# A change to a kernel

A Trainium2 kernel in raw Bass. Each change is traced through the code before it is run; then its result is given, and at the end why.

## The inputs

From the reference program:

~~~python
kernel_name = 'mk_perceiver_d2_seqx_r8_3d9806'
~~~

The reference program's inputs, by name, type and shape:

~~~text
x: float32 [32, 32, 128]
ctx_1024: float32 [32, 257, 128]
L0_attn_Wk: float32 [128, 128]
L0_attn_Wv: float32 [128, 128]
L0_attn_Wr: float32 [128, 128]
L0_attn_Wo: float32 [128, 128]
L0_attn_time_decay: float32 [128]
L0_attn_time_first: float32 [128]
L0_attn_time_mix_key: float32 [128]
L0_attn_time_mix_value: float32 [128]
L0_attn_time_mix_receptance: float32 [128]
L0_ffn_shared_up: float32 [512, 128]
L0_ffn_shared_gate: float32 [512, 128]
L0_ffn_shared_down: float32 [128, 512]
L0_ffn_routed_up: float32 [7, 512, 128]
L0_ffn_routed_gate: float32 [7, 512, 128]
L0_ffn_routed_down: float32 [7, 128, 512]
L0_ffn_router_w: float32 [7, 128]
L1_xattn_w1: float32 [128, 512]
L1_xattn_b1: float32 [512]
L1_xattn_w2: float32 [512, 128]
L1_xattn_b2: float32 [128]
L1_xattn_g1: float32 [128]
L1_xattn_beta1: float32 [128]
L1_xattn_g2: float32 [128]
L1_xattn_beta2: float32 [128]
L1_xattn_g3: float32 [128]
L1_xattn_beta3: float32 [128]
L1_attn_Wq: float32 [128, 128]
L1_attn_bq: float32 [128]
L1_attn_Wk: float32 [128, 128]
L1_attn_bk: float32 [128]
L1_attn_Wv: float32 [128, 128]
L1_attn_bv: float32 [128]
L1_attn_Wo: float32 [128, 128]
L1_attn_bo: float32 [128]
L1_attn_Whel: float32 [16, 64, 8]
L1_attn_bhel: float32 [16, 64]
L1_ffn_gate: float32 [128, 16]
L1_ffn_W1: float32 [16, 128, 256]
L1_ffn_b1: float32 [16, 256]
L1_ffn_W2: float32 [16, 256, 128]
L1_ffn_b2: float32 [16, 128]
~~~

## The kernel

This version passes the check below. Parts that the changes do not touch are left out, as marked.

~~~python
import math
from contextlib import ExitStack
import concourse.bass as bass
from concourse import mybir
F32 = mybir.dt.float32
F32R = mybir.dt.float32r
BF16 = mybir.dt.bfloat16
I32 = mybir.dt.int32
ALU = mybir.AluOpType
ACT = mybir.ActivationFunctionType
AX = mybir.AxisListType
P = 128
NSEQ, T, D = 32, 32, 128
NT = NSEQ * T // P
HT = NT // 2
HN = HT * P
SPT = P // T
SPH = SPT * HT
S = 257
EPS = 1e-5
NE0, FF0, TOP0 = 8, 512, 2
NE1, FF1, TOP1 = 16, 256, 3
FFD = 512
NH, HD, HP = 16, 8, 32
# ... lines 25 to 28 left out
VECS = [("tmk", 1), ("tmv", 1), ("tmr", 1), ("td", 1), ("tf", 1), ("db1", FFD // P), ("bqE", 2), ("bkE", 2), ("bqD", 4), ("bkD", 4),
        ("b1m", NE1 * FF1 // P)]
MATS = [("Wk", D), ("Wv", D), ("Wr", D), ("Wo", D), ("router", NE0 - 1), ("dw1", FFD), ("dw2", FFD),
# ... lines 32 to 36 left out
def offsets(table):
    at, out = 0, {}
# ... lines 39 to 42 left out
VEC_AT, VEC_W = offsets(VECS)
MAT_AT, MAT_W = offsets(MATS)
ROW_AT, ROW_W = offsets(ROWS)
CON_AT, CON_W = offsets(CONSTS)
def build(nc, d):
    with ExitStack() as ctx:
        def sb(name, shape, dt=F32):
            return ctx.enter_context(nc.sbuf_tensor(name, shape, dt))
        def sem(name):
            return ctx.enter_context(nc.semaphore(name))
        turn = [ctx.enter_context(nc.psum_tensor(f"turn{k}", [P, 512], F32)) for k in range(2)]
        pair = [ctx.enter_context(nc.psum_tensor(f"pair{k}", [P, 2, 512], F32)) for k in range(3)]
        bank = [turn[k][:, :] for k in range(2)] + [pair[k][:, j, :] for k in range(3) for j in range(2)]
        vec = sb("vec", [P, VEC_W])
        mat = sb("mat", [P, MAT_W])
# ... lines 58 to 65 left out
        Y = sb("Y", [P, NT, D])
        Y2b = sb("Y2b", [P, NT * D + 8])
        Y2 = Y2b[:, 0:NT * D].rearrange("p (t h) -> p t h", t=NT)
        YT = sb("YT", [P, NT * P])
        st = sb("st", [P, NT, 6])
        mv = sb("mv", [P, NT, 2])
        ve, ry, rt = sb("ve", [P, NT]), sb("ry", [P, NT]), sb("rt", [P, NT])
# ... lines 73 to 78 stand in the diff
        arena_r = sb("arena_r", [P, NSEQ * (S + 2 * D)], F32R)
        zT = arena[:, 0:NSEQ * S].rearrange("p (b s) -> p b s", s=S)
        z = arena[:, NSEQ * S:NSEQ * (S + 2 * D)].rearrange("p (b c h) -> p b c h", c=2, h=D)
        zkey = sb("zkey", [P, NT, D])
        pkey = sb("pkey", [P, NT])
        work = sb("work", [P, 18 * HN + 8])
        W0C, W1C = 3 * FF0, 2 * 2 * FF1
# ... lines 86 to 90 left out
        wraw = sb("wraw", [P, W0C])
        wh = [sb(f"wh{k}", [P, W0C], F32R) for k in range(2)]
        wl = [sb(f"wl{k}", [P, W0C], F32R) for k in range(2)]
        xch = [sb(f"xch{k}", [P, HN], F32R) for k in range(2)]
        xcl = [sb(f"xcl{k}", [P, HN], F32R) for k in range(2)]
        ph = [sb(f"ph{k}", [P, HN], F32R) for k in range(2)]
        pl = [sb(f"pl{k}", [P, HN], F32R) for k in range(2)]
        def slot(k, n=1):
            return work[:, k * HN:(k + n) * HN]
        def vcol(name, k=0, n=1):
            return vec[:, VEC_AT[name][0] + k:VEC_AT[name][0] + k + n]
        def mcol(name, k=0, n=None):
            a, w = MAT_AT[name]
            return mat[:, a + k:a + k + (w if n is None else n)]
        def rcol(name):
            return row[:, ROW_AT[name][0]:ROW_AT[name][0] + D]
        def ccol(name):
            return con[:, CON_AT[name][0]:CON_AT[name][0] + CON_AT[name][1]]
        def half(buf, h):
            return buf[:, h * HT:(h + 1) * HT, :].rearrange("p t h -> p (t h)")
        def yt(h):
            return YT[:, h * HN:(h + 1) * HN]
        def blk(ap, i):
            return ap[:, i * P:(i + 1) * P]
        ident = ccol("ident")
# ... lines 116 to 125 left out
        mix_w = lambda s, g: work[:, 13 * HN + (3 * s + g) * D:13 * HN + (3 * s + g + 1) * D]
        act_out = [slot(1), slot(2)]
        moe_copy = lambda h: slot(5 + h)
        g3f = work[0:3 * NE1, 7 * HN:9 * HN]
        sprob, spT, smask = (lambda h: slot(11 + h)), (lambda h: slot(13 + h)), (lambda h: slot(15 + h))
        hid = lambda h: slot(4 * h, 4)
# ... lines 132 to 140 stand in the diff
        oT = lambda h: slot(16)
        hsum, hm = (lambda u: hstat[:, 16 * (u % 2):16 * (u % 2) + 16]), hstat[:, 32:48]
# ... lines 143 to 160 stand in the diff
        zT_loaded, z_loaded = ([sem(f"{n}_loaded{t}") for t in range(NT)] for n in ("zT", "z"))
        rw_loaded = sem("rw_loaded")
        dve_step, act_step, pool_step = sem("dve_step"), sem("act_step"), sem("pool_step")
        const_ready = sem("const_ready")
        eps_ready, n_var, n_inv = sem("eps_ready"), sem("n_var"), sem("n_inv")
        tok_ready = sem("tok_ready")
        tr_done = sem("tr_done")
        feat_ready = sem("feat_ready")
        y_hi, y_lo, y_lo2 = sem("y_hi"), sem("y_lo"), sem("y_lo2")
        c_scores, c_max, c_probs, c_key, c_ptr, c_pT, c_out, c_x = (
            sem("c_" + n) for n in ("scores", "max", "probs", "key", "ptr", "pT", "out", "x"))
        k_turned, k_seq, k_spread, k_key = (sem("k_" + n) for n in ("turned", "seq", "spread", "key"))
        r_decay = sem("r_decay")
        r_omt, r_w, r_kvr, r_er, r_arg, r_relu, r_exp, r_rw, r_out = (
            sem("r_" + n) for n in ("omt", "w", "kvr", "er", "arg", "relu", "exp", "rw", "out"))
        m_logits, m_shift, m_exp, m_parts, m_gT, m_g3, m_gf = (
            sem("m_" + n) for n in ("logits", "shift", "exp", "parts", "gT", "g3", "gf"))
        LOGITS, MIXED_OUT = [bank[0], bank[6]], [bank[2], bank[6]]
# ... lines 179 to 187 stand in the diff
            "wload", "whi", "wsplit", "gbc", "xcm", "xch", "xcp", "gate", "mm", "act", "mul", "hi", "prod", "down",
            "copied", "back", "x")} for k in range(2)]
        stored = sem("stored")
# ... lines 191 to 201 left out
        WC = FF0
        WCH0, WCH1 = W0C // WC, W1C // WC
# ... lines 204 to 215 left out
        def _(sp):
            xv = d["x"].rearrange("(t p) h -> p t h", p=P)
            sp.dma_start(X[:, :, :], xv).then_inc(x_loaded, 16)
            sp.dma_start(con[:, :], d["con"]).then_inc(con_loaded, 16)
            sp.dma_start(zlast[:, :], d["zlast"].rearrange("s t h -> s (t h)")).then_inc(zl_loaded, 16)
            for t in range(NT):
                sp.dma_start(zT[:, SPT * t:SPT * t + SPT, :], d["zT"][t]).then_inc(zT_loaded[t], 16)
                sp.dma_start(z[:, SPT * t:SPT * t + SPT, :, :], d["z"][t]).then_inc(z_loaded[t], 16)
            sp.dma_start(vec[:, :], d["vec"]).then_inc(rw_loaded, 16)
# ... lines 225 to 238 stand in the diff
                with sp.Fori(1, n) as e:
                    sp.wait_ge(m["wsplit"], (WCH0, WCH1)[k] * e)
                    sp.dma_start(wraw[:, 0:cols], w[bass.ds(e, 1), :, :].rearrange("e p n -> p (e n)"))\
                        .then_inc(m["wload"], 16)
            ov = d["out"].rearrange("(t p) h -> p t h", p=P)
            for h in range(2):
                sp.wait_ge(moe[1]["x"], h + 1)
                sp.dma_start(ov[:, h * HT:(h + 1) * HT, :], X[:, h * HT:(h + 1) * HT, :]).then_inc(stored, 16)
            sp.wait_ge(stored, 32)
        @block.tensor
        def _(pe):
            turns = [0]
            def turn4(src):
                n = turns[0]
                turns[0] += 1
                pe.wait_ge(tok_ready, n + 1)
                if n >= 2:
                    pe.wait_ge(feat_ready, n - 1)
                for i in range(HT):
                    last = pe.transpose(blk(bank[n % 2], i), src(i), ident)
                last.then_inc(tr_done, 1)
                return n + 1
            def mm3(out, ah, al, bh, bl, start, stop):
                pe.matmul(out, ah, bh, start=start, stop=False)
                pe.matmul(out, ah, bl, start=False, stop=False)
                return pe.matmul(out, al, bh, start=False, stop=stop)
# ... lines 265 to 324 left out
            def moe0():
# ... lines 326 to 333 left out
                def gate(i, q):
                    k, h, f = STEPS0[q % len(STEPS0)]
                    pe.wait_ge(m["act"], len(STEPS0) * i + q + FREE0["act"])
                    a, cols = slice(f * P, (f + 1) * P), slice(h * HN, (h + 1) * HN)
# ... lines 338 to 343 left out
                def shared_value(q):
                    cols = slice(STEPS0[q][1] * HN, (STEPS0[q][1] + 1) * HN)
# ... lines 346 to 395 left out
            def moe1():
# ... lines 397 to 405 left out
                def up(i, q):
                    k, h, f = STEPS1[q % len(STEPS1)]
                    base = len(STEPS1) * i
                    cols = slice(h * HN, (h + 1) * HN)
# ... lines 410 to 515 left out
            for h in range(2):
# ... lines 517 to 519 left out
                for f in range(FFD // P):
# ... lines 521 to 525 left out
                    pe.matmul(bank[2 + u % 2], blk(mcol("dw1"), f), yt(h), start=True, stop=True).then_inc(f_h, 1)
                pe.wait_ge(f_relu, (h + 1) * (FFD // P))
                pe.wait_ge(c_pT, 2 * NT)
                for i in range(HT):
                    for f in range(FFD // P):
# ... lines 531 to 577 stand in the diff
                    pe.wait_ge(h_norm, 4 * u + 4)
                    pe.wait_ge(h_dq, u + 1)
                    pe.wait_ge(h_dk, u + 1)
                if 2 * u + p == 0:
                    pe.wait_ge(h_vb, HT)
                if 2 * u + p >= 1:
                    pe.wait_ge(h_sxa, 2 * u + p)
                    pe.wait_ge(h_sxd, 2 * u + p)
# ... lines 586 to 600 stand in the diff
                    pe.wait_ge(feat_ready, 17)
                for i in range(HT):
                    last = pe.transpose(blk(bank[0], i), blk(ex(u), i), ident)
                last.then_inc(h_et, 1)
            def weigh_values(u):
# ... lines 606 to 616 stand in the diff
                    last = pe.matmul(blk(bank[1], i), blk(ets(u), i), blk(vb(h * HT + i), g), start=True, stop=True)
                last.then_inc(h_pv, 1)
            def values(t, b):
                by_slot = mcol("WvT").rearrange("p (g s x) -> p s g x", g=4, s=4)
                for s in range(4):
                    for j in range(SPT):
                        c = (t * SPT + j) * T
                        last = pe.matmul(b[32 * s:32 * s + 32, 32 * j:32 * j + 32], YT[:, c:c + T], by_slot[:, s],
                                         start=True, stop=True)
                last.then_inc(h_v, 1)
            def turn_results(h):
                if h == 0:
                    pe.wait_ge(h_ets, 5)
                turn4(lambda i: Y[:, h * HT + i, :])
            def project_out(h):
                if h == 0:
                    pe.wait_ge(h_o, 5)
                pe.wait_ge(feat_ready, 17 + h)
                for i in range(HT):
# ... lines 636 to 687 stand in the diff
                if h == 1:
                    pe.wait_ge(h_x, 2)
                n = turn4(lambda i: Y[:, h * HT + i, :])
                pe.wait_ge(feat_ready, n)
# ... lines 692 to 694 left out
        def _(act):
            count = {"turn": 0, "step": 0, "norm": 0}
            def step(ins):
                count["step"] += 1
                ins.then_inc(act_step, 1)
                act.wait_ge(act_step, count["step"])
            def copy_turned(dst):
                n = count["turn"]
                count["turn"] += 1
                act.wait_ge(tr_done, n + 1)
                act.activation(dst, bank[n % 2], ACT.Copy).then_inc(feat_ready, 1)
# ... lines 706 to 715 left out
            def weights_hi(m, load, k, c, free):
# ... lines 717 to 719 left out
                cols = slice(c * WC, (c + 1) * WC)
                act.activation(wh[k][:, cols], wraw[:, cols], ACT.Copy).then_inc(m["whi"], 1)
            scale = float(D) ** -0.5
# ... lines 723 to 810 left out
            for h in range(2):
                act.wait_ge(a_masked, h + 1)
                for i in range(HT):
                    t = h * HT + i
                    last = act.activation(blk(sprob(h), i), blk(smask(h), i), ACT.Exp, bias=nmx[:, t:t + 1],
                                          scale=scale, accum_out=ssum[:, t:t + 1])
# ... lines 817 to 830 left out
            for h in range(2):
                copy_turned(yt(h))
                act.wait_ge(c_key, 2 * NT)
                for f in range(FFD // P):
                    u = h * (FFD // P) + f
                    act.wait_ge(f_h, u + 1)
                    act.activation(hid(h)[:, f * HN:(f + 1) * HN], bank[2 + u % 2], ACT.Relu,
                                   bias=vcol("db1", f)).then_inc(f_relu, 1)
                    if f == 0:
                        inverse_std(1 - h)
            def squares(m):
                if m >= 2:
                    act.wait_ge(h_n2, m - 1)
                for j in range(2):
                    n = 2 * m + j
                    act.wait_ge(h_hel, n + 1)
                    act.activation(sq(m)[:, j * HN:(j + 1) * HN], bank[2 + n % 4], ACT.Square).then_inc(h_sq, 1)
            def inverse(m):
                act.wait_ge(h_n2, m + 1)
                step(act.activation(n2(m), n2(m), ACT.Ln, scale=float(2 ** 20), bias=lntiny[:, :]))
                act.activation(n2(m), n2(m), ACT.Exp, scale=-0.5, bias=(cq, ck)[m % 2][:, :]).then_inc(h_inv, 1)
            def extract(u, p):
                act.wait_ge(h_s, 2 * u + p + 1)
                if u >= 2:
                    act.wait_ge(h_exp, u - 1)
                for j in (2, 3):
# ... lines 857 to 894 stand in the diff
                        act.wait_ge(h_pv, u - 3)
                    act.activation(ets(u - 2), bank[0], ACT.Copy).then_inc(h_ets, 1)
                if u < len(HEL):
# ... lines 898 to 913 stand in the diff
            round_turned(0)
            m = moe[1]
            act.sem_inc(m["act"], FREE1["act"])
            inverse_std(1)
            copy_turned(yt(1))
# ... lines 919 to 921 left out
            def relu(i, q):
# ... lines 923 to 928 left out
                at = 4 * NF1 * i + (VEC_AT["b1m"][0] + q // (2 * NF1) * NF1 + f)
# ... lines 930 to 949 left out
        def _(pool):
            pool.memset(zerob[:, :], 0.0)
            pool.memset(cq[:, :], LN2 * 10 + math.log(QF))
# ... lines 953 to 958 stand in the diff
            pool.tensor_copy(selb[:, :], con[:, CON_AT["sel0"][0]:CON_AT["sel1"][0] + CON_AT["sel1"][1]])\
                .then_inc(pool_step, 1)
            pool.wait_ge(pool_step, 1)
            pool.memset(omt[:, :], 1.0).then_inc(r_omt, 1)
# ... lines 963 to 969 stand in the diff
                c = slice(h * HN, (h + 1) * HN)
                pool.tensor_tensor(yTl[:, c], YT[:, c], yTh[:, c].bitcast(F32), ALU.subtract).then_inc(y_lo, 1)
            def weights_lo(m, nch, load, k):
                for c in range(nch):
                    cols = slice(c * WC, (c + 1) * WC)
                    pool.wait_ge(m["whi"], nch * load + c + 1)
                    pool.tensor_tensor(wl[k][:, cols], wraw[:, cols], wh[k][:, cols].bitcast(F32), ALU.subtract)\
                        .then_inc(m["wsplit"], 1)
            def pool_body0(i, last):
                weights_lo(moe[0], WCH0, 2 * i + 1, 1)
                if not last:
                    weights_lo(moe[0], WCH0, 2 * i + 2, 0)
            weights_lo(moe[0], WCH0, 0, 0)
            y_rest(0, 1)
# ... lines 984 to 1005 stand in the diff
                    pool.wait_ge(h_norm, 2 * m - 2)
                s4 = sq(m).rearrange("p (j c m) -> p j c m", j=2, c=2)
                pool.tensor_tensor(n2(m).rearrange("p (j m) -> p j m", j=2), s4[:, :, 0], s4[:, :, 1], ALU.add)\
                    .then_inc(h_n2, 1)
            def pair_hi(src, k, c):
                cols = slice(c * WC, (c + 1) * WC)
                own_wait(pool)
                pool.tensor_copy(wh[1 - k][:, cols], src[:, cols]).then_inc(moe[1]["whi"], 1)
            def pair_lo(src, load, k, c):
                cols = slice(c * WC, (c + 1) * WC)
                pool.wait_ge(moe[1]["whi"], WCH1 * load + c + 1)
# ... lines 1017 to 1025 stand in the diff
                    pair_hi(first_pair, 0, m - 7)
                if m in (9, 10):
                    pair_lo(first_pair, 0, 0, m - 9)
            def split_pair(load, k, free):
                pool.wait_ge(moe[1]["wload"], 16 * load + 16)
                pool.wait_ge(moe[1]["down"], free)
# ... lines 1032 to 1043 left out
        def _(dve):
            count = {"step": 0, "norm": 0}
            def step(ins):
                count["step"] += 1
                ins.then_inc(dve_step, 1)
                dve.wait_ge(dve_step, count["step"])
# ... lines 1050 to 1152 left out
            def routing_parts(w, call, meanwhile=None):
# ... lines 1154 to 1162 left out
                for h in range(2):
                    dve.wait_ge(m_gT, 2 * call + h + 1)
                    src = GATES_T[call][h][0:3 * w, 0:HN]
                    c = slice(h * HN, (h + 1) * HN)
                    dve.tensor_copy(g3b[0:3 * w, c], src).then_inc(m_g3, 1)
            def add_experts(m, h):
                dve.wait_ge(m["back"], h + 1)
# ... lines 1170 to 1175 stand in the diff
                if t == 5:
                    dve.wait_ge(c_x, HT)
                    var[0] = statistics((0,), X)
                if t == NT:
                    normal((0,), X, Y, var[0])
# ... lines 1181 to 1306 left out
            def other_norms(t):
                if t == 0:
                    norm1(1, var[1])
                if t == 6:
                    dve.wait_ge(c_x, NT + HT)
# ... lines 1312 to 1333 stand in the diff
                return statistics((h,), Y2)
            def decoder_end(h, n):
# ... lines 1336 to 1360 stand in the diff
                    dve.wait_ge(h_exp, u - 1)
                for j in (0, 1):
                    rows = slice(T * j, T * j + T)
                    last = dve.tensor_copy(own_scores(u, p, rows), own_banks(rows))
                last.then_inc(h_sxd, 1)
            def normalise(m):
                dve.wait_ge(h_inv, m + 1)
                if m >= 4:
                    dve.wait_ge(h_s, 2 * (m // 2) - 2)
                for j in range(2):
                    n = 2 * m + j
                    inv = n2(m)[:, j * 256:(j + 1) * 256].rearrange("p (b s) -> p b s", s=T // 2)
# ... lines 1373 to 1377 left out
            def value_blocks(t, b):
                dve.wait_ge(h_v, HT if t < HT else t // 2 * 2 + 2)
                keep = ccol("slot4").rearrange("p (a s x) -> p a s x", a=1, s=4).to_broadcast([P, 4, 4, HD])
                for j in range(SPT):
                    v = b[:, 32 * j:32 * j + 32].rearrange("p (g a x) -> p g a x", g=4, a=1).to_broadcast([P, 4, 4, HD])
                    last = dve.tensor_tensor(vb(t).rearrange("p (g b s x) -> p b g s x", g=4, b=4, s=4)[:, j], v, keep,
                                             ALU.mult)
                last.then_inc(h_vb, 1)
            def softmax_shift(u):
                dve.wait_ge(h_sxd, 2 * u + 2)
                dve.wait_ge(h_sxa, 2 * u + 2)
                s3 = sx(u).rearrange("p (g t) -> p g t", t=T)
                step(dve.tensor_reduce(hm, s3, AX.X, ALU.max))
                top = hm.rearrange("p (g a) -> p g a", a=1).to_broadcast([P, NH, T])
                dve.tensor_tensor(s3, s3, top, ALU.subtract).then_inc(h_sub, 1)
# ... lines 1393 to 1397 left out
            def result(u):
# ... lines 1399 to 1401 left out
                for j in range(SPT):
                    rows = slice(T * j, T * j + T)
                    inv = hsum(u)[rows, :].rearrange("p (i s a) -> p i s a", i=4, a=1).to_broadcast([T, HT, 4, HD])
# ... lines 1405 to 1407 left out
                last.then_inc(h_o, 1)
                if g == 3:
                    dve.wait_ge(h_o, u + 1)
                    v = Y[:, h * HT:(h + 1) * HT, :]
                    dve.tensor_tensor(v, v, along("bv"), ALU.add).then_inc(tok_ready, 1)
                    xv = X[:, h * HT:(h + 1) * HT, :]
                    step(dve.tensor_tensor(xv, xv, along("bo"), ALU.add))
# ... lines 1415 to 1457 stand in the diff
            dve.sem_inc(m["mul"], FREE1["mul"])
            dve.sem_inc(m["prod"], FREE1["prod"])
            dve.wait_ge(h_x, 2)
            layernorm((1,), X, Y)
# ... lines 1462 to 1486 left out
def kernel(**inputs):
# ... lines 1488 to 1499 left out
    def strips(m):
# ... lines 1501 to 1506 left out
    whel = np.zeros((2, 8, HD, NH // 2, 2, 2, 2, HP), f32)
    bhel = np.zeros((2, 2, HP, NH // 2, 2), f32)
    for u in range(NH // 2):
        for j in range(2):
            hd = 2 * u + j
# ... lines 1512 to 1515 left out
    whel = whel.reshape(P, -1)
    bhel = bhel.reshape(P, -1)
    hbias = np.zeros((34, 3 * FF0), f32)
# ... lines 1519 to 1526 left out
            "bqD": strips(a["L1_attn_bq"][:, None]).reshape(4, P).T, "bkD": strips(a["L1_attn_bk"][:, None]).reshape(4, P).T,
# ... lines 1528 to 1532 left out
            "WkD": strips(a["L1_attn_Wk"]), "gate": a["L1_ffn_gate"]}
    rows = {"g1": a["L1_xattn_g1"], "be1": a["L1_xattn_beta1"], "g2": a["L1_xattn_g2"], "be2": a["L1_xattn_beta2"],
# ... lines 1535 to 1580 left out
~~~

## The check

Each version is built for the chip and then run in the instruction-level simulator with its race detector on. The run must end, and the outputs must be finite and agree with the reference within bounds. A version can fail by a data race, a semaphore race, a deadlock, NaN or inf, wrong values, a read of memory that it has not written, or a refusal by the build. The simulator fills memory that was never written with NaN and refuses most reads of bytes that still belong to an earlier tile.

## Change 1, to the kernel above

~~~diff
--- before.py
+++ after.py
@@ -73,6 +73,7 @@
         nmx, ssum = sb("nmx", [P, NT]), sb("ssum", [P, NT])
         omt, tdn, step_bias = sb("omt", [P, 3]), sb("tdn", [P, 1]), sb("step_bias", [P, 2])
         hstat, lntiny = sb("hstat", [P, 48]), sb("lntiny", [P, 1])
+        hc = sb("hc", [P, 28])
         eps = sb("eps", [P, 1])
         with nc.sbuf_tensor("arena", [P, NSEQ * (S + 2 * D)], F32) as arena:
             pass
@@ -132,9 +133,15 @@
         HEL = [(u // 4, u % 4) for u in range(8)]
         aslot = lambda k: arena[:, k * HN:(k + 1) * HN]
         rot = lambda n: aslot(n % 8)
-        dot_q, dot_k = (lambda u: aslot(8 + u % 2)), (lambda u, k: aslot(10 + 2 * k + u % 2))
+        dot_q, dot_k = (lambda u: aslot(8 + u % 3)), (lambda u, k: aslot(11 + 3 * k + u % 3))
         rslot = lambda k: arena_r[:, k * HN:(k + 1) * HN]
-        qe_h, qe_l = (lambda h, w: rslot(22 + 4 * h + 2 * w)), (lambda h, w: rslot(23 + 4 * h + 2 * w))
+        stack = lambda u, w: rslot(22 + 2 * w + u % 2)
+        by_parity = lambda v: v.rearrange("p (m c) -> p c m", c=2)
+        two_rows = lambda v: v.rearrange("p (c m) -> p c m", c=2)
+        q_bias, k_bias = (lambda g: hc[:, g:g + 1]), (lambda g: hc[:, 4 + g:5 + g])
+        q_bias_lo, k_bias_lo = (lambda g: hc[:, 8 + g:9 + g]), (lambda g: hc[:, 12 + g:13 + g])
+        k_bias_even = lambda g: hc[:, 24 + g:25 + g]
+        m_even, m_odd, m_second, m_third, m_bias, m_rest = (hc[:, 16 + i:17 + i] for i in range(6))
         sq = lambda m: slot(4 + 2 * (m % 2), 2)
         n2 = lambda m: slot(8 + m % 2)
         sx, ex, ets = (lambda u: slot(10 + u % 2)), (lambda u: slot(12 + u % 2)), (lambda u: slot(14 + u % 2))
@@ -143,18 +150,16 @@
         vb_at = [Y2b[:, 0:HN], wraw[:, 0:HN], arena[:, 30 * HN:31 * HN], arena[:, 31 * HN:32 * HN],
                  Y2b[:, HN:2 * HN], wraw[:, HN:2 * HN], wraw[:, 2 * HN:3 * HN], slot(17)]
         vb = lambda t: vb_at[t]
-        bias_at, ones = [ph[0], ph[1], pl[0]], pl[1]
-        def hel_bias(k):
-            r, c = (0, k) if k < 12 else (32, k - 12)
-            return blk(bias_at[c // 4], c % 4), ones[:, 8 * r:8 * r + 256]
         def own_banks(rows):
             return pair[2][rows, :, :].rearrange("p j (i k t) -> p j i k t", i=2, k=2)[:, :, :, :, rows]
         def own_scores(u, p, rows):
             return sx(u)[rows, :].rearrange("p (i j k t) -> p j i k t", i=4, j=2, k=2)[:, :, 2 * p:2 * p + 2]
-        def whel(parts, k):
-            c = k * P if k < 12 else W1C + (k - 12) * P
-            return parts[k // 12][:, c:c + P]
-        first_pair = arena[:, 14 * HN:16 * HN]
+        HEL_HI = 11
+        def whel(b, par):
+            buf, b = (wh[0], b) if b < HEL_HI else (wl[0], b - HEL_HI)
+            at = b * P + T * (1 - par)
+            return buf[:, at:at + P]
+        first_pair = arena[:, 26 * HN:28 * HN]
         def parts_of(w):
             return gpart[:, 0:NT * 3 * w].rearrange("p (t n) -> p t n", t=NT)
         x_loaded, con_loaded, par_loaded, zl_loaded = sem("x_loaded"), sem("con_loaded"), sem("par_loaded"), sem("zl_loaded")
@@ -179,9 +184,9 @@
         GATES_T = [[b.bitcast(BF16) for b in two] for two in (bank[6:8], bank[0:2])]
         a_scores, a_masked, a_out, a_y2 = (sem("a_" + n) for n in ("scores", "masked", "out", "y2"))
         f_h, f_relu, f_out, f_sum = (sem("f_" + n) for n in ("h", "relu", "out", "sum"))
-        h_w, bias_loaded, h_bias, bias_zero = sem("h_w"), sem("bias_loaded"), sem("h_bias"), sem("bias_zero")
-        h_e, h_eh, h_ec, h_hel, h_sq, h_n2, h_inv, h_norm, h_d, h_dq, h_dk, h_v, h_vb = (
-            sem("h_" + n) for n in ("e", "eh", "ec", "hel", "sq", "n2", "inv", "norm", "d", "dq", "dk", "v", "vb"))
+        h_w, h_zero, h_mask, strips_loaded, qk_loaded = (sem(n) for n in ("h_w", "h_zero", "h_mask", "strips_loaded", "qk_loaded"))
+        h_hel, h_sq, h_n2, h_inv, h_norm, h_d, h_dq, h_hk, h_qs, h_dk, h_v, h_vb = (
+            sem("h_" + n) for n in ("hel", "sq", "n2", "inv", "norm", "d", "dq", "hk", "qs", "dk", "v", "vb"))
         h_s, h_sxa, h_sxd, h_sub, h_exp, h_sum, h_et, h_ets, h_pv, h_o, h_out, h_x = (
             sem("h_" + n) for n in ("s", "sxa", "sxd", "sub", "exp", "sum", "et", "ets", "pv", "o", "out", "x"))
         moe = [{n: sem(f"moe{k}_{n}") for n in (
@@ -225,14 +230,36 @@
             n = MAT_AT["dw1"][0]
             sp.dma_start(mat[:, 0:n], d["mat"][:, 0:n]).then_inc(rw_loaded, 16)
             sp.dma_start(wraw[:, :], d["w0"][0]).then_inc(moe[0]["wload"], 16)
-            sp.dma_start(mat[:, n:MAT_W], d["mat"][:, n:MAT_W]).then_inc(par_loaded, 16)
+            a, w = MAT_AT["Whel"]
+            sp.dma_start(mat[:, n:a], d["mat"][:, n:a]).then_inc(par_loaded, 16)
+            sp.dma_start(mat[:, a + w:MAT_W], d["mat"][:, a + w:MAT_W]).then_inc(par_loaded, 16)
             sp.dma_start(row[:, :], d["row"].to_broadcast([P, ROW_W])).then_inc(par_loaded, 16)
             sp.dma_start(mb2[:, :], d["mb2"]).then_inc(par_loaded, 16)
+            sp.wait_ge(h_zero, 1)
+            blocks = lambda v: v.rearrange("p (b x) -> p b x", x=P)
+            raw, bias = blocks(d["mat"][:, a:a + w]), blocks(d["hbias"])
+            for s in range(4):
+                for rep in range(3):
+                    r = T * s + HD * rep
+                    sp.dma_start(hc[r:r + HD, 0:8], d["vec"][T * s:T * s + HD, VEC_AT["bqD"][0]:VEC_AT["bqD"][0] + 8])\
+                        .then_inc(qk_loaded, 16)
+            for s in range(4):
+                j, k = s // 2, s % 2
+                for g in range(4):
+                    pr = 2 * g + k
+                    hd = 2 * pr + j
+                    to = slice(64 * j + T, 64 * j + 2 * T)
+                    for rep in range(3):
+                        r = T * s + HD * rep
+                        sp.dma_start(blocks(mat[r:r + HD, a:a + w])[:, 2 * pr:2 * pr + 2, to],
+                                     raw[hd % 8 * HD:hd % 8 * HD + HD, 2 * pr:2 * pr + 2, 64 * j:64 * j + T])\
+                            .then_inc(strips_loaded, 16)
+                    r, b = (0, 2 * pr) if pr < 6 else (32, 2 * pr - 12)
+                    sp.dma_start(blocks(mat[T * s + 24:T * s + 26, a:a + w])[:, 2 * pr:2 * pr + 2, to],
+                                 bias[r:r + 2, b:b + 2, 64 * j:64 * j + T]).then_inc(strips_loaded, 16)
             for k, (w, cols, n) in enumerate(((d["w0"], W0C, NE0), (d["w1"], W1C, NE1 // 2))):
                 m = moe[k]
                 if k == 1:
-                    sp.wait_ge(moe[0]["wsplit"], NE0 * WCH0)
-                    sp.dma_start(wraw[0:34, :], d["hbias"]).then_inc(bias_loaded, 16)
                     sp.wait_ge(c_x, 2 * NT)
                     sp.dma_start(first_pair, w[0]).then_inc(m["wload"], 16)
                     sp.wait_ge(h_pv, len(HEL))
@@ -531,47 +558,38 @@
                         last = pe.matmul(blk(bank[4 + h], i), blk(hid(h), f * HT + i), blk(mcol("dw2"), f),
                                          start=f == 0, stop=f == FFD // P - 1)
                 last.then_inc(f_out, 1)
-            def project(h, w, b):
-                parity = yt(h).rearrange("p (m c) -> p c m", c=2)
-                for g in range(2):
-                    for c in range(2):
-                        last = pe.matmul(b[64 * c:64 * c + 64, g * 256:(g + 1) * 256],
-                                         mcol(("WqE", "WkE")[w], g * 64, 64), parity[:, c, :], start=True, stop=True)
-                last.then_inc(h_e, 1)
             def dots(u, w):
                 h, g = HEL[u]
                 cols = slice(h * HN, (h + 1) * HN)
-                if u >= 1:
-                    pe.wait_ge((h_dq, h_dk)[w], u)
+                if g == 0 and w == 0:
+                    pe.wait_ge(y_lo, 2 + h)
                 if w == 0:
-                    if u >= 3:
-                        pe.wait_ge(h_ets, u - 2)
-                    if u in (3, 4):
-                        pe.wait_ge(h_ec, u)
-                    if u >= 5:
-                        pe.wait_ge(h_vb, min(HT + 2 * (u - 4), NT))
-                    if u == 7:
-                        pe.wait_ge(feat_ready, 17)
+                    if u >= 1:
+                        pe.wait_ge(h_dq, u)
+                    if u >= 4:
+                        pe.wait_ge(h_ets, u - 3)
+                    if u >= 6:
+                        pe.wait_ge(h_vb, HT + 2 * (u - 5))
                 else:
-                    if u >= 3:
-                        pe.wait_ge(h_o, u - 2)
-                    if u == 7:
-                        pe.wait_ge(h_x, 1)
+                    if u >= 1:
+                        pe.wait_ge(h_dk, u)
+                    if u == 3:
+                        pe.wait_ge(feat_ready, 16)
+                    if u >= 4:
+                        pe.wait_ge(h_o, u - 3)
                 mm3(bank[w], blk(xch[w], g), blk(xcl[w], g), yTh[:, cols], yTl[:, cols], True, True).then_inc(h_d, 1)
             def rotate(u, w, j):
-                h, g = HEL[u]
-                n, pr = 4 * u + 2 * w + j, 2 * g + j
+                n = 4 * u + 2 * w + j
+                if j == 0:
+                    pe.wait_ge((h_qs, h_dk)[w], u + 1)
                 if n == 3:
                     pe.wait_ge(f_sum, 2)
                 if n >= 4:
                     pe.wait_ge(h_norm, n - 3)
-                cols = slice((pr // 4) * 256, (pr // 4 + 1) * 256)
                 for c in range(2):
-                    bias, one = hel_bias(2 * pr + c)
-                    o = bank[2 + n % 4][:, c * 256:(c + 1) * 256]
-                    pe.matmul(o, bias, one, start=True, stop=False)
-                    last = mm3(o, whel(wh, 2 * pr + c), whel(wl, 2 * pr + c), qe_h(h, w)[:, cols], qe_l(h, w)[:, cols],
-                               False, True)
+                    for par in range(2):
+                        last = pe.matmul(bank[2 + n % 4][:, c * 256:(c + 1) * 256], whel(4 * (u % 4) + 2 * j + c, par),
+                                         stack(u, w)[:, par * 256:(par + 1) * 256], start=par == 0, stop=par == 1)
                 last.then_inc(h_hel, 1)
             def score(u, p):
                 if p == 0:
@@ -586,15 +604,20 @@
                 for i in range(2):
                     cols = slice((2 * p + i) * P, (2 * p + i + 1) * P)
                     for k in range(2):
-                        for n, (a, b) in enumerate(((rot(4 * u + k), rot(4 * u + 2 + k)), (dot_q(u), dot_k(u, k)))):
-                            for j in range(2):
-                                rows = slice(64 * j, 64 * j + 64)
-                                last = pe.matmul(pair[2][:, j, (2 * i + k) * P:(2 * i + k + 1) * P], a[rows, cols],
-                                                 b[rows, cols], start=n == 0, stop=n == 1, skip_group_check=True)
+                        for j in range(2):
+                            o = pair[2][:, j, (2 * i + k) * P:(2 * i + k + 1) * P]
+                            rows = slice(64 * j, 64 * j + 64)
+                            pe.matmul(o, rot(4 * u + k)[rows, cols], rot(4 * u + 2 + k)[rows, cols],
+                                      start=True, stop=False, skip_group_check=True)
+                        for j in range(2):
+                            o = pair[2][:, j, (2 * i + k) * P:(2 * i + k + 1) * P]
+                            rows = slice(64 * j, 64 * j + 64)
+                            last = pe.matmul(o, dot_q(u)[rows, cols], dot_k(u, k)[rows, cols],
+                                             start=False, stop=True, skip_group_check=True)
                 last.then_inc(h_s, 1)
             def turn_weights(u):
                 pe.wait_ge(h_exp, u + 1)
-                pe.wait_ge(h_dq, min(u + 3, 8))
+                pe.wait_ge(h_dq, min(u + 4, 8))
                 if u >= 1:
                     pe.wait_ge(h_ets, u)
                 if u == 5:
@@ -606,11 +629,9 @@
                 h, g = HEL[u]
                 pe.wait_ge(h_ets, u + 1)
                 pe.wait_ge(h_vb, HT * (h + 1))
-                pe.wait_ge(h_dk, min(u + 3, 8))
+                pe.wait_ge(h_dk, min(u + 4, 8))
                 if u >= 1:
                     pe.wait_ge(h_o, u)
-                if u == 0:
-                    pe.wait_ge(feat_ready, 16)
                 if u == 5:
                     pe.wait_ge(h_x, 1)
                 for i in range(HT):
@@ -636,52 +657,40 @@
                     last = pe.matmul(blk(bank[1], i), blk(oT(h), i), mcol("WoT"), start=True, stop=True)
                 last.then_inc(h_out, 1)
             n = turn4(lambda i: Y[:, i, :])
+            pe.wait_ge(h_w, 1)
+            for w in range(2):
+                dots(0, w)
             pe.wait_ge(feat_ready, n)
-            for w in range(2):
-                project(0, w, bank[6 + w])
-            pe.wait_ge(h_w, 1)
-            pe.wait_ge(h_bias, 1)
+            for t in range(HT):
+                values(t, blk(bank[6], t))
             for u in range(len(HEL) + 2):
-                if u % 4 == 0 and u < len(HEL):
-                    pe.wait_ge(y_lo, 2 + u // 4)
-                    pe.wait_ge(h_ec, 2 + u // 2)
                 if u < len(HEL):
                     for w in range(2):
-                        dots(u, w)
-                    for w in range(2):
-                        if u == 2 and w == 1:
-                            pe.wait_ge(h_dk, 3)
-                            turn4(lambda i: Y[:, HT + i, :])
                         for j in range(2):
                             rotate(u, w, j)
-                if u == 0:
-                    for t in range(HT):
-                        values(t, blk(bank[6], t))
-                if u >= 2 and u != 8:
+                if u + 1 < len(HEL):
+                    for w in range(2):
+                        dots(u + 1, w)
+                if u == 7:
+                    project_out(0)
+                if 1 <= u <= len(HEL):
+                    score(u - 1, 0)
+                if u >= 2:
                     turn_weights(u - 2)
                 if 1 <= u <= len(HEL):
-                    score(u - 1, 0)
-                if u == 8:
-                    turn_weights(6)
-                    score(7, 1)
-                if 2 <= u <= 5:
-                    pe.wait_ge(h_dq, u + 1)
+                    score(u - 1, 1)
+                if u == 1:
+                    pe.wait_ge(h_dk, 3)
+                    turn4(lambda i: Y[:, HT + i, :])
+                if u in (4, 5):
+                    pe.wait_ge(h_dq, u + 2)
                     pe.wait_ge(h_ets, u - 1)
-                    if u == 2:
-                        pe.wait_ge(feat_ready, 16)
-                    if u <= 3:
-                        project(1, u - 2, bank[0])
-                    else:
-                        for t in (2 * (u - 4), 2 * (u - 4) + 1):
-                            values(HT + t, blk(bank[0], t))
+                    for t in (2 * (u - 4), 2 * (u - 4) + 1):
+                        values(HT + t, blk(bank[0], t))
                 if u == 6:
                     turn_results(0)
                 if u >= 2:
                     weigh_values(u - 2)
-                if 1 <= u < len(HEL):
-                    score(u - 1, 1)
-                if u == 6:
-                    project_out(0)
             turn_results(1)
             project_out(1)
             for h in range(2):
@@ -857,38 +866,40 @@
                     rows = slice(T * j, T * j + T)
                     last = act.activation(own_scores(u, p, rows), own_banks(rows), ACT.Copy)
                 last.then_inc(h_sxa, 1)
-            def project(h, w, b):
-                act.wait_ge(h_e, 2 * h + w + 1)
-                for g in range(2):
-                    c = slice(g * 256, (g + 1) * 256)
-                    last = act.activation(qe_h(h, w)[:, c], b[:, c], ACT.Identity, bias=vcol(("bqE", "bkE")[w], g))
-                last.then_inc(h_eh, 1)
+            def prep(u):
+                g = u % 4
+                act.wait_ge(h_d, 2 * u + 1)
+                if u >= 3:
+                    act.wait_ge(h_s, 2 * u - 4)
+                act.activation(dot_q(u), bank[0], ACT.Identity, bias=q_bias(g))
+                act.activation(two_rows(stack(u, 0)), by_parity(bank[0]), ACT.Identity, bias=q_bias_lo(g), scale=m_second)\
+                    .then_inc(h_dq, 1)
+                act.wait_ge(h_d, 2 * u + 2)
+                act.activation(dot_k(u, 0), bank[1], ACT.Identity, bias=k_bias_even(g), scale=m_even)
+                act.activation(two_rows(stack(u, 1)), by_parity(bank[1]), ACT.Identity, bias=k_bias_lo(g), scale=m_second)\
+                    .then_inc(h_hk, 1)
             inverse_std(0)
             copy_turned(yt(0))
-            for w in range(2):
-                project(0, w, bank[6 + w])
             round_turned(0)
+            act.wait_ge(h_w, 1)
+            prep(0)
             inverse_std(1)
             for u in range(len(HEL) + 2):
                 if u < len(HEL):
-                    act.wait_ge(h_d, 2 * u + 1)
-                    if u >= 2:
-                        act.wait_ge(h_s, 2 * u - 2)
-                    act.activation(dot_q(u), bank[0], ACT.Identity, bias=vcol("bqD", u % 4)).then_inc(h_dq, 1)
+                    squares(2 * u)
+                    squares(2 * u + 1)
                 if u >= 2:
                     act.wait_ge(h_sub, u - 1)
                     if u >= 4:
                         act.wait_ge(h_et, u - 3)
                         act.wait_ge(h_sum, u - 3)
                     act.activation(ex(u - 2), sx(u - 2), ACT.Exp, scale=0.5 * float(HD) ** -0.5).then_inc(h_exp, 1)
+                if u + 1 < len(HEL):
+                    prep(u + 1)
                 if u < len(HEL):
-                    squares(2 * u)
-                    if u == 2:
-                        copy_turned(yt(1))
-                    squares(2 * u + 1)
                     inverse(2 * u)
-                if u == 8:
-                    extract(7, 0)
+                if 1 <= u <= len(HEL):
+                    extract(u - 1, 0)
                 if u >= 2:
                     act.wait_ge(h_et, u - 1)
                     if u >= 4:
@@ -898,16 +909,13 @@
                     inverse(2 * u + 1)
                 if u == 0:
                     inverse_std(1)
-                if u == 2:
+                if 1 <= u <= len(HEL):
+                    extract(u - 1, 1)
+                if u == 1:
+                    copy_turned(yt(1))
                     round_turned(1)
-                if 1 <= u < len(HEL):
-                    extract(u - 1, 0)
-                if u in (2, 3):
-                    project(1, u - 2, bank[0])
                 if u == 6:
                     copy_turned(oT(0))
-                if 1 <= u <= len(HEL):
-                    extract(u - 1, 1)
             inverse_std(0)
             copy_turned(oT(1))
             copy_turned(yt(0))
@@ -953,6 +961,8 @@
             pool.memset(lntiny[:, :], 1e-26)
             pool.memset(eps[:, :], EPS).then_inc(eps_ready, 1)
             pool.memset(ck[:, :], LN2 * 10)
+            pool.memset(hc[:, :], 0.0)
+            pool.memset(mcol("Whel"), 0.0).then_inc(h_zero, 1)
             pool.wait_ge(con_loaded, 16)
             pool.tensor_copy(identb[:, :], ident)
             pool.memset(g3b[:, :], 0.0)
@@ -963,7 +973,7 @@
             pool.wait_ge(rw_loaded, 32)
             pool.wait_ge(r_omt, 1)
             pool.tensor_tensor(omt[:, :], omt[:, :], vcol("tmk", 0, 3), ALU.subtract).then_inc(r_omt, 1)
-            pool.wait_ge(par_loaded, 3 * 16)
+            pool.wait_ge(par_loaded, 4 * 16)
             pool.sem_inc(const_ready, 1)
             def y_rest(h, n):
                 pool.wait_ge(y_hi, n)
@@ -984,22 +994,35 @@
             bodies(pool, NE0 // 2, pool_body0)
             pool.wait_ge(moe[0]["down"], SUMMED[0][1])
             pool.wait_ge(tok_ready, 8)
-            for b in bias_at:
-                pool.memset(b[:, :].bitcast(F32), 0.0)
-            pool.memset(ones[:, :].bitcast(F32), 0.0).then_inc(pool_step, 1)
-            pool.wait_ge(pool_step, 2)
-            for r in (0, 32):
-                pool.memset(ones[r:r + 2, 8 * r:8 * r + 256].bitcast(F32), 1.0).then_inc(bias_zero, 1)
-            pool.wait_ge(bias_zero, 2)
-            parts = [(wh[0][:, :], wl[0][:, :], mcol("Whel", 0, W0C)),
-                     (wh[1][:, W1C:W1C + HN], wl[1][:, W1C:W1C + HN], mcol("Whel", W0C, HN)),
-                     (xch[0][:, :], xcl[0][:, :], mcol("WqD")), (xch[1][:, :], xcl[1][:, :], mcol("WkD"))]
-            for hi, lo, w in parts:
+            pool.memset(wl[0][:, 5 * P:5 * P + T].bitcast(F32), 0.0)
+            a = MAT_AT["WqD"][0]
+            qk = mat[:, a:a + 8 * P].rearrange("p (s x) -> p s x", x=T)
+            for rep in (1, 2):
+                pool.tensor_copy(qk[:, :, HD * rep:HD * rep + HD], qk[:, :, 0:HD]).then_inc(pool_step, 1)
+            pool.wait_ge(qk_loaded, 12 * 16)
+            pool.wait_ge(h_mask, 7)
+            pool.tensor_scalar(hc[:, 0:8], hc[:, 0:8], m_bias, None, ALU.add).then_inc(pool_step, 1)
+            pool.wait_ge(strips_loaded, 64 * 16)
+            whole = HEL_HI * P + T
+            parts = [(wh[0][:, 0:whole], mcol("Whel", 0, whole)), (wl[0][:, 0:5 * P], mcol("Whel", HEL_HI * P, 5 * P))]
+            for w, raw in parts:
+                pool.tensor_scalar(w, raw, m_third, None, ALU.mult).then_inc(pool_step, 1)
+            pool.wait_ge(pool_step, 4)
+            pool.tensor_scalar(hc[:, 8:16], hc[:, 0:8], m_second, None, ALU.mult)
+            pool.tensor_scalar(hc[:, 24:28], hc[:, 4:8], m_even, None, ALU.mult)
+            strips = [(xch[0][:, :], xcl[0][:, :], mcol("WqD")), (xch[1][:, :], xcl[1][:, :], mcol("WkD"))]
+            for hi, lo, w in strips:
                 pool.tensor_copy(hi, w).then_inc(pool_step, 1)
-            pool.wait_ge(pool_step, 6)
-            for hi, lo, w in parts:
+            pool.wait_ge(pool_step, 8)
+            for w, raw in parts:
+                pool.tensor_tensor(w, raw, w.bitcast(F32), ALU.subtract)
+            for hi, lo, w in strips:
                 last = pool.tensor_tensor(lo, w, hi.bitcast(F32), ALU.subtract)
             last.then_inc(h_w, 1)
+            def stack_q(u):
+                pool.wait_ge(h_dq, u + 1)
+                s = two_rows(stack(u, 0))
+                pool.tensor_tensor(s, by_parity(dot_q(u)), s.bitcast(F32), ALU.subtract).then_inc(h_qs, 1)
             def add_squares(m):
                 pool.wait_ge(h_sq, 2 * m + 2)
                 if m >= 2:
@@ -1017,9 +1040,12 @@
                 pool.tensor_tensor(wl[1 - k][:, cols], src[:, cols], wh[1 - k][:, cols].bitcast(F32), ALU.subtract)\
                     .then_inc(moe[1]["wsplit"], 1)
             y_rest(0, 3)
+            stack_q(0)
             for m in range(2 * len(HEL)):
                 add_squares(m)
-                if m == 6:
+                if m % 2 == 1 and m // 2 + 1 < len(HEL):
+                    stack_q(m // 2 + 1)
+                if m == 3:
                     y_rest(1, 4)
                 if m in (7, 8):
                     pool.wait_ge(moe[1]["wload"], 16)
@@ -1170,6 +1196,13 @@
                 dve.tensor_tensor(half(X, h), BACK[h], half(X, h), ALU.add).then_inc(m["x"], 1)
             dve.wait_ge(x_loaded, 16)
             layernorm((0, 1), X, Y)
+            in_strip = ident.rearrange("p (s x) -> p s x", x=T)
+            dve.wait_ge(h_zero, 1)
+            for m, v in ((m_even, in_strip[:, 0:4:2, 0:8]), (m_odd, in_strip[:, 1:4:2, 0:8]), (m_second, in_strip[:, :, 8:16]),
+                         (m_third, in_strip[:, :, 16:24]), (m_bias, in_strip[:, :, 24:T]), (m_rest, in_strip[:, :, 25:26])):
+                dve.tensor_reduce(m, v, AX.XY, ALU.add).then_inc(h_mask, 1)
+            dve.wait_ge(h_mask, 6)
+            dve.tensor_tensor(m_third, m_third, m_rest, ALU.add).then_inc(h_mask, 1)
             dve.wait_ge(k_key, 2)
             var = [0, 0]
             def first_half(t):
@@ -1312,22 +1345,11 @@
                     norm2(0, statistics((0,), Y2))
             cross(1, other_norms)
             norm2(1, statistics((1,), Y2))
-            def stage_bias():
-                dve.wait_ge(bias_loaded, 16)
-                dve.wait_ge(bias_zero, 2)
-                for c, b in enumerate(bias_at):
-                    raw = wraw[0:34, c * HN:(c + 1) * HN]
-                    step(dve.tensor_copy(b[0:34, :], raw))
-                    last = dve.scalar_tensor_tensor(b[0:34, :], b[0:34, :].bitcast(F32), ccol("biaslo")[0:34, :], raw,
-                                                    ALU.mult, ALU.add)
-                last.then_inc(h_bias, 1)
             def decoder_sum(h):
                 dve.wait_ge(tok_ready, 13 + h)
                 dve.wait_ge(tr_done, 13 + h)
                 v = Y2[:, h * HT:(h + 1) * HT, :]
                 step(dve.tensor_tensor(v, v, along("b2"), ALU.add))
-                if h == 0:
-                    stage_bias()
                 dve.wait_ge(f_out, h + 1)
                 dve.tensor_tensor(half(Y2, h), bank[4 + h], half(Y2, h), ALU.add).then_inc(f_sum, 1)
                 dve.wait_ge(f_sum, h + 1)
@@ -1336,25 +1358,17 @@
                 normal((h,), Y2, Y2, n, lambda h: step(affine(h, Y2, "g3", "be3")))
                 step(dve.tensor_tensor(half(X, h), half(Y2, h), half(X, h), ALU.add))
                 return statistics((h,), X)
-            def split_qk(h, w, b):
-                dve.wait_ge(h_eh, 2 * h + w + 1)
-                for g in range(2):
-                    c = slice(g * 256, (g + 1) * 256)
-                    last = dve.scalar_tensor_tensor(qe_l(h, w)[:, c], b[:, c], vcol(("bqE", "bkE")[w], g),
-                                                    qe_h(h, w)[:, c].bitcast(F32), ALU.add, ALU.subtract)
-                last.then_inc(h_ec, 1)
             normal((0,), X, Y, decoder_end(0, decoder_sum(0)))
             var[1] = decoder_sum(1)
-            for w in range(2):
-                split_qk(0, w, bank[6 + w])
             var[1] = decoder_end(1, var[1])
-            def mask_dot(u):
-                dve.wait_ge(h_d, 2 * u + 2)
-                if u >= 2:
-                    dve.wait_ge(h_s, 2 * u - 2)
-                bias = vcol("bkD", u % 4)
-                dve.tensor_scalar(dot_k(u, 0), bank[1], bias, ccol("maskA"), ALU.add, ALU.mult)
-                dve.tensor_scalar(dot_k(u, 1), bank[1], bias, ccol("maskB"), ALU.add, ALU.mult).then_inc(h_dk, 1)
+            def keys(u):
+                dve.wait_ge(h_hk, u + 1)
+                if u >= 3:
+                    dve.wait_ge(h_s, 2 * u - 4)
+                dve.tensor_scalar(dot_k(u, 1), bank[1], k_bias(u % 4), m_odd, ALU.add, ALU.mult)
+                s = two_rows(stack(u, 1))
+                dve.scalar_tensor_tensor(s, by_parity(bank[1]), k_bias(u % 4), s.bitcast(F32), ALU.add, ALU.subtract)\
+                    .then_inc(h_dk, 1)
             def extract(u, p):
                 dve.wait_ge(h_s, 2 * u + p + 1)
                 if u >= 2:
@@ -1415,43 +1429,36 @@
             def add_out(h):
                 dve.wait_ge(h_out, h + 1)
                 dve.tensor_tensor(half(X, h), bank[1], half(X, h), ALU.add).then_inc(h_x, 1)
-            dve.wait_ge(h_bias, 1)
+            dve.wait_ge(h_w, 1)
+            keys(0)
+            for t in range(HT):
+                value_blocks(t, blk(bank[6], t))
             for u in range(len(HEL) + 2):
-                if u < len(HEL):
-                    mask_dot(u)
                 if u == 8:
                     extract(7, 0)
                 if u >= 2:
                     softmax_sum(u - 2)
+                if 1 <= u < len(HEL):
+                    extract(u - 1, 0)
+                if u == 7:
+                    add_out(0)
+                if u + 1 < len(HEL):
+                    keys(u + 1)
                 if u == 9:
                     var[0] = statistics((0,), X)
                 if u < len(HEL):
                     normalise(2 * u)
-                if 1 <= u < len(HEL):
-                    extract(u - 1, 0)
-                if u < len(HEL):
                     normalise(2 * u + 1)
                 if u == 0:
-                    for t in range(HT):
-                        value_blocks(t, blk(bank[6], t))
-                if u == 1:
                     normal((1,), X, Y, var[1])
-                if u in (2, 3):
-                    split_qk(1, u - 2, bank[0])
                 if u in (4, 5):
                     for t in (2 * (u - 4), 2 * (u - 4) + 1):
                         value_blocks(HT + t, blk(bank[0], t))
-                if u == 8:
-                    extract(7, 1)
-                    softmax_shift(7)
+                if 1 <= u <= len(HEL):
+                    extract(u - 1, 1)
+                    softmax_shift(u - 1)
                 if u >= 2:
                     result(u - 2)
-                if 1 <= u < len(HEL):
-                    extract(u - 1, 1)
-                if u == 6:
-                    add_out(0)
-                if 1 <= u < len(HEL):
-                    softmax_shift(u - 1)
             normal((0,), X, Y, var[0])
             add_out(1)
             m = moe[1]
~~~

### Trace

1. The diff, in order.
 - `hc` [P,28] is new.
 - `dot_q` and `dot_k` rotate over three slots (arena 8-10, 11-16). `stack` takes arena_r 22-25, and `first_pair` moves to 26-27.
 - `whel` reads `wh[0]`/`wl[0]` at a parity-dependent offset.
 - Semaphores `h_zero, h_mask, strips_loaded, qk_loaded, h_hk, h_qs` are new; `bias_loaded, h_bias, bias_zero, h_e, h_eh, h_ec` go.
 - SP loads `mat` around Whel, then issues 12 `hc` and 64 strip DMAs.
 - PE drops `project`; `rotate` becomes two matmuls per block, and the loop is reordered.
 - ACT gets `prep`, Pool builds strips and `stack_q`, and DVE builds masks and `keys`.

2. DMA counts. `par_loaded` receives two mat parts, row and mb2: four, against `4 * 16`. `qk_loaded`: 4 x 3 = 12. `strips_loaded`: 16 pairs (s, g) x (3 + 1) = 64. Each wait needs the full count, so no partial completion satisfies it. The zeroing of `hc` and Whel precedes these DMAs through `sp.wait_ge(h_zero, 1)`. The Whel columns are no longer in the other mat loads.

3. Are the weight windows written? Block 10 with par=0 reads columns 1312 to 1439 of `wh[0]`; `whole` is 11*128+32 = 1440. Block 15 is local block 4 in `wl[0]`: par=0 reads 544 to 671, of which 0-639 come from parts and 640-671 from the memset. Data sits at columns 32-63 and 96-127; offset 32 moves it to outputs 0-31 and 64-95, offset 0 leaves it. Both parities fill all output rows, and start on par=0 with stop on par=1 sums them.

4. Does the stacked product give the old precision? Stack rows 0-7 and 16-23 carry rounded q, rows 8-15 carry q minus its rounding. Weights on rows 0-15 are the rounded weight, rows 16-23 the remainder through `m_third`. Rows 24+ of the stack are 1, because `m_bias` is added to the bias. Weight row 24 becomes bias high and row 25 bias low through `m_rest`. Rows 26-31 have zero weights. Head mapping is hd = 2(2g+k)+j, strip 2j+k, which agrees with the score rows 64j and rotation k.

5. Pool counter: selb 1, copies 2-3, `hc` add 4, two parts 5-6, two strips 7-8. The wait for 4 covers replication and bias, the wait for 8 covers every rounded source. `h_w` is on the last subtract, and Pool completion order is the one the counter already relies on.

6. Do three dot slots suffice? `prep(3)` reuses slot 8 and waits `h_s` 2, which is score(0,1). `prep(7)` waits 10, which is score(4,1). For stacks, `prep(u)` waits h_d 2u+1, and `dots(u)` follows `rotate(u-1)` in PE order; the skill's TensorE page says matmuls complete in program order. The old stack at u-2 is therefore consumed. `keys(u)` waits `h_hk`, so ACT and DVE do not read bank 1 together.

7. Pipeline at u=0: rotate(0) needs h_qs 1 and h_dk 1. Pool and DVE give these before their loops. dots(1) follows, then prep(1), then inverse(0) and inverse(1), then normalise. At u=1 rotate waits h_norm 1 to 4, all from DVE's u=0. PE runs dots(2) before score(0,0), while DVE extracts before keys(2); dots(2) needs only h_dq 2 and h_dk 2. The second-half turn waits h_dk 3, which score(0,0) lets DVE reach. ACT's copy gives feat_ready 16, required by dots(3). No cycle here.

8. Middle and end. At u=4, values(4) and values(5) wait h_dq 6 and h_ets 3; both come from ACT's u=4 work, after PE dots(5) and turn_weights(2). dots(6) waits h_vb 6 and dots(7) waits h_vb 8, reached in DVE u=4 and u=5. At u=6 turn_results uses result(3), completed in u=5. At u=7 project_out(0) waits h_o 5 from DVE u=6, and DVE's add_out(0) precedes keys but needs only that projection. weigh_values(5) then gets h_x 1. At u=8 and 9 the extractions and sums have their scores. This drains.

9. Moved memory: stack ends at arena slot 25, `first_pair` is 26-27, and values use 30-31. Pool's first pair goes into `wh[1]`/`wl[1]`, while rotation reads only index 0. No overlap results.

10. DVE masks. `in_strip = ident.rearrange(...)` is a view of `con`, written by SP's con DMA with `then_inc(con_loaded, 16)`. The reads are `dve.tensor_reduce(m, v, AX.XY, ALU.add)`. What orders them after that DMA? DVE waits `x_loaded` 16, runs the first layernorm, then waits `h_zero` 1. Pool increments `h_zero` on the Whel memset before its own `pool.wait_ge(con_loaded, 16)`. So `h_zero` carries nothing about con. `x_loaded` covers another DMA; the skill's DMA page says completion is not FIFO per issuing engine.

11. Could the layernorm carry con? Its visible parts are statistics on X, ACT's inverse deviation gated by `eps_ready`, and normalisation; `eps_ready` is also incremented before Pool's con wait. `k_key` comes after the masks. The helper body and ACT's opening are among the left-out lines, so a hidden con wait cannot be excluded. On the printed lines none exists.

12. Weighing: counts, algebra, slot lifetimes and the wait graph close. The remaining fault is early and independent of the decoder schedule: DVE reads the identity in `con` while the con DMA is not ordered before it. The forecast is a data race, with moderate certainty because of the unseen helper lines.

Verdict before the run: it fails with a data race (chance of passing: 42 in 100).

### Result

The version passed the check. It also gave the right result on a Trainium2 chip.

## Why change 1 passed

A near version failed with a data race:

~~~text
PsumBankConflict: PSUM bank conflict (core 0): Activation READ(turn1) and the earlier DVE READ(turn1) both use PSUM bank 1, partitions 0-31, and nothing orders them: the earlier instruction is DVE instruction #610 and engine Activation is only synchronized with DVE instructions through #593.
[cut]
~~~

From that version to this one (the hunks that bear on the fault; 7 others are left out):

~~~diff
--- before.py
+++ after.py
@@ -875,4 +876,5 @@
                     .then_inc(h_dq, 1)
                 act.wait_ge(h_d, 2 * u + 2)
+                act.activation(dot_k(u, 0), bank[1], ACT.Identity, bias=k_bias_even(g), scale=m_even)
                 act.activation(two_rows(stack(u, 1)), by_parity(bank[1]), ACT.Identity, bias=k_bias_lo(g), scale=m_second)\
                     .then_inc(h_hk, 1)
@@ -1359,11 +1362,9 @@
             var[1] = decoder_sum(1)
             var[1] = decoder_end(1, var[1])
-            def mask_dot(u):
-                dve.wait_ge(h_d, 2 * u + 2)
+            def keys(u):
+                dve.wait_ge(h_hk, u + 1)
                 if u >= 3:
                     dve.wait_ge(h_s, 2 * u - 4)
-                dve.tensor_scalar(dot_k(u), bank[1], k_bias(u % 4), m_first, ALU.add, ALU.mult)
-            def stack_k(u):
-                dve.wait_ge(h_hk, u + 1)
+                dve.tensor_scalar(dot_k(u, 1), bank[1], k_bias(u % 4), m_odd, ALU.add, ALU.mult)
                 s = two_rows(stack(u, 1))
                 dve.scalar_tensor_tensor(s, by_parity(bank[1]), k_bias(u % 4), s.bitcast(F32), ALU.add, ALU.subtract)\
@@ -1430,11 +1431,8 @@
                 dve.tensor_tensor(half(X, h), bank[1], half(X, h), ALU.add).then_inc(h_x, 1)
             dve.wait_ge(h_w, 1)
-            mask_dot(0)
-            stack_k(0)
+            keys(0)
             for t in range(HT):
                 value_blocks(t, blk(bank[6], t))
             for u in range(len(HEL) + 2):
-                if u + 1 < len(HEL):
-                    mask_dot(u + 1)
                 if u == 8:
                     extract(7, 0)
@@ -1446,5 +1444,5 @@
                     add_out(0)
                 if u + 1 < len(HEL):
-                    stack_k(u + 1)
+                    keys(u + 1)
                 if u == 9:
                     var[0] = statistics((0,), X)
~~~

The version holds because two engines that read the same keys in `bank[1]` are put in sequence. In `prep(u)`, ACT waits `h_d` at `2 * u + 2` and reads `bank[1]` twice; its second read carries `.then_inc(h_hk, 1)`. `keys(u)` starts with `dve.wait_ge(h_hk, u + 1)`, so both DVE reads come after. The next fill is closed too: `dots(u + 1, 1)` waits `h_dk` at `u + 1`, so the next ACT read follows the DVE reads.

In the near version `mask_dot(u)` waited `dve.wait_ge(h_d, 2 * u + 2)`, the same matmul signal that releases ACT, and from u = 3 also `h_s` at `2 * u - 4`, which an older score matmul raises; neither wait covers ACT's read. It read `bank[1]`, and only `stack_k(u)` waited for `h_hk`. The message names an Activation read and an earlier DVE read of turn1, bank 1, with nothing between them. DVE instruction #610 is likely a `mask_dot` read and the ACT one likely in `prep`; the message does not name the helper lines. The passing version replaces the single `m_first` product on DVE with an even-key product on ACT and an odd-key product on DVE behind `h_hk`.

The deciding rule is in the message and in the Trainium skill's PSUM page: two engines may not access one bank and quadrant together, reads against reads included.

The trace in hindsight. Step 12 went wrong, on the question that steps 10 and 11 raised. The facts in step 10 stand: `h_zero` and `x_loaded` do not cover the con DMA. Step 12 then called the `in_strip` read "not ordered before it" and made that the forecast, although step 11 had said that the printed lines could not exclude an ordering.

The printed code shows how weak that inference was. `turn4` reads `ident` after waiting only `tok_ready` and `feat_ready`, in code that the passing kernel already has; missing printed waits for con therefore prove no race. The accepted version performs the mask reads, so it does not have the forecast fault in the checker's eyes; which wait orders them is not printed.

Step 6 reached the deciding line, "keys(u) waits `h_hk`", in one clause, and step 12 gave it no weight. Step 8 has a small slip: at u=7 `add_out(0)` precedes no `keys` call, because `u + 1 < len(HEL)` is false there and `keys(7)` already ran at u=6; the conclusion that the pipeline drains is not affected. The counts recheck: 12 and 64 DMAs, Pool steps up to 8, columns 1312 to 1439 and 544 to 671, `h_s` values 2 and 10.

To carry over. When a change makes ACT and DVE both read one PSUM bank and quadrant after the same matmul, check that one engine waits on the other's last read and that the next matmul into the bank waits for the later reader. A shared wait on the matmul orders neither reader against the other.
